# Conditioned recurrent stack: tanh RNN, demodulated projection, GRU, and gated memory layer

A Trainium2 kernel in raw Bass, and a series of changes to it. Each change is traced through the code, then its result is given.

The kernel keeps all T time steps of `X` in SBUF and rewrites them in place through three software-pipelined passes named `rnn`, `modulate` and `gates`. The first and last four steps of each pass are unrolled in Python, and a hardware loop of `GROUPS - 2` trips covers the rest, four steps per trip. The tensor engine does transposes and matmuls into eight PSUM banks, the scalar engine applies biases and activation functions, and the vector and pool engines do elementwise work, staging and most of the fp16 hi/lo splits. In `gates`, each weight and activation is a scaled pair of fp16 tensors, and `product` adds three of the four cross products in fp32. Counting semaphores, most of whose targets come from the step through `n(k)`, order every exchange between engines.

## The inputs

The reference program's inputs, by name, type and shape:

~~~text
x: float32 [128, 64, 256]
cond_1024: float32 [128, 256]
L0_cond_Wx: float32 [256, 256]
L0_cond_Wh: float32 [256, 256]
L0_cond_b: float32 [256]
L1_cond_weight: float32 [1, 256, 256, 1]
L2_cond_Wz: float32 [512, 256]
L2_cond_bz: float32 [256]
L2_cond_Wr: float32 [512, 256]
L2_cond_br: float32 [256]
L2_cond_Wh: float32 [512, 256]
L2_cond_bh: float32 [256]
L2_cond_Wp: float32 [256, 256]
L2_cond_bp: float32 [256]
L3_cond_w_W: float32 [512, 512]
L3_cond_w_b: float32 [512]
L3_cond_wx_W: float32 [256, 256]
L3_cond_wx_b: float32 [256]
L3_cond_wh_W: float32 [256, 256]
L3_cond_wh_b: float32 [256]
~~~

## The kernel

This version passes the check below.

~~~python
import concourse.bass as bass
from concourse import mybir
from concourse.alu_op_type import AluOpType as ALU
from contextlib import ExitStack
F32 = mybir.dt.float32
F16 = mybir.dt.float16
I32 = mybir.dt.int32
ACT = mybir.ActivationFunctionType
AX = mybir.AxisListType.X
P = 128
D = 256
KC = D // P
UNROLL = 4
class Count:
    def __init__(self, eng, first):
        self.eng, self.first, self.known = eng, first, {}
    def __call__(self, k):
        if isinstance(self.first, int):
            return self.first + k
        if k not in self.known:
            self.known[k] = self.eng.snap(self.first + k)
        return self.known[k]
def build_kernel(nc, a, out):
    B, T, _ = a["x"].shape
    L = T * D // D
    assert B == P and T % UNROLL == 0 and a["x"].shape[2] == D
    GROUPS = T // UNROLL
    W_EXP, A_EXP = 14, 9
    CW = KC * D
    Z0, R0, C0, G0, P0, MX0, MH0, CHUNKS = 0, 2, 4, 6, 10, 11, 12, 14
    XMAX, HMAX = CHUNKS, CHUNKS + 1
    SZ, SR, SC, SG, SP, SM, SA = range(7)
    NS = 7
    ctx = ExitStack()
    with ctx:
        def sb(name, shape, dt=F32):
            return ctx.enter_context(nc.sbuf_tensor(name, shape, dt))
        def sem(name):
            return ctx.enter_context(nc.semaphore(name))
        X = sb("X", [P, T * D])
        X_il = X[:, :].rearrange("p (i l) -> p i l", l=L)
        stage = sb("stage", [P, 2, D])
        xT = sb("xT", [P, 2, KC, B])
        ident = sb("ident", [P, P])
        ones = sb("ones", [P, D])
        cond = sb("cond", [P, D])
        condT = sb("condT", [P, KC, B])
        condT2 = sb("condT2", [P, KC, B])
        wx0 = sb("wx0", [P, KC, D])
        wh0 = sb("wh0", [P, KC, D])
        b0 = sb("b0", [P, KC])
        h0T = sb("h0T", [P, 2, KC, B])
        w1 = sb("w1", [P, KC, D])
        w1T = sb("w1T", [P, KC, D])
        w1T2 = sb("w1T2", [P, KC, D])
        norm_v = sb("norm_v", [P, D])
        norm_s = sb("norm_s", [P, D])
        norm_r = sb("norm_r", [P, D])
        norm_q = sb("norm_q", [P, D])
        gain = sb("gain", [P, D])
        ey = sb("ey", [P, 2, D])
        eyT = sb("eyT", [P, 2, KC, B])
        mod = sb("mod", [P, 2, D])
        W = sb("W", [P, CHUNKS * CW])
        W_hi = sb("W_hi", [P, CHUNKS * CW], F16)
        W_lo = sb("W_lo", [P, CHUNKS * CW], F16)
        bz = sb("bz", [P, KC])
        br = sb("br", [P, KC])
        bc = sb("bc", [P, KC])
        bp = sb("bp", [P, KC])
        bg = sb("bg", [P, 2 * KC])
        bx = sb("bx", [P, KC])
        bm = sb("bm", [P, KC])
        bm_s = sb("bm_s", [P, KC])
        xmax = sb("xmax", [P, T])
        peak = sb("peak", [P, CHUNKS + 2])
        peak_all = sb("peak_all", [P, CHUNKS + 2])
        top = sb("top", [P, NS])
        power = sb("power", [P, NS])
        scale = sb("scale", [P, NS])
        undo = sb("undo", [P, NS])
        undo_sum = sb("undo_sum", [P, NS])
        scale_m = sb("scale_m", [P, 1])
        chunk_scale = sb("chunk_scale", [P, CHUNKS])
        x2T = sb("x2T", [P, 2, KC * B])
        x2_hi = sb("x2_hi", [P, KC * B], F16)
        x2_lo = sb("x2_lo", [P, KC * B], F16)
        rT = sb("rT", [P, KC * B])
        zT = sb("zT", [P, KC * B])
        cT = sb("cT", [P, KC * B])
        rh = sb("rh", [P, KC * B])
        rh_hi = sb("rh_hi", [P, KC * B], F16)
        rh_lo = sb("rh_lo", [P, KC * B], F16)
        zh = sb("zh", [P, KC * B])
        keep = sb("keep", [P, KC * B])
        zc = sb("zc", [P, KC * B])
        h2 = sb("h2", [P, 2, KC * B])
        h2p = sb("h2p", [P, KC * B])
        pT = sb("pT", [P, KC * B])
        h2_hi = sb("h2_hi", [P, KC * B], F16)
        h2_lo = sb("h2_lo", [P, KC * B], F16)
        x3T = sb("x3T", [P, UNROLL, KC * B])
        x3_hi = sb("x3_hi", [P, KC * B], F16)
        x3_lo = sb("x3_lo", [P, KC * B], F16)
        hidT = sb("hidT", [P, KC * B])
        outT = sb("outT", [P, KC * B])
        one_o = sb("one_o", [P, KC * B])
        oh = sb("oh", [P, KC * B])
        mem_h = sb("mem_h", [P, KC * B])
        mem = sb("mem", [P, KC * B])
        mT = sb("mT", [P, KC * B])
        om = sb("om", [P, KC * B])
        h3 = sb("h3", [P, 2, KC * B])
        h3_hi = sb("h3_hi", [P, KC * B], F16)
        h3_lo = sb("h3_lo", [P, KC * B], F16)
        x4T = sb("x4T", [P, 2, KC * B])
        banks = [ctx.enter_context(nc.psum_tensor(f"bank{i}", [P, 512], F32)) for i in range(8)]
        pre = banks[0:2]
        tin = banks[2:4]
        tout = banks[4:6]
        setup_ps = banks[6:8]
        mod_ps = banks[4:6]
        R_ps, Z_ps, C_ps, HID_ps, OUT_ps, M_ps, XIN_ps, XOUT_ps = banks
        x_loaded = sem("x_loaded")
        small_loaded = sem("small_loaded")
        w1_loaded = sem("w1_loaded")
        weights_loaded = sem("weights_loaded")
        ident_zero = sem("ident_zero")
        ident_ready = sem("ident_ready")
        pad_ready = sem("pad_ready")
        ones_ready = sem("ones_ready")
        staged = sem("staged")
        x_transposed = sem("x_transposed")
        xT_ready = sem("xT_ready")
        cond_transposed = sem("cond_transposed")
        condT_ready = sem("condT_ready")
        rnn_sum = sem("rnn_sum")
        rnn_h = [sem(f"rnn_h{k}") for k in range(KC)]
        h_transposed = sem("h_transposed")
        x1_ready = sem("x1_ready")
        w1_transposed = sem("w1_transposed")
        w1T_ready = sem("w1T_ready")
        norm_sum = sem("norm_sum")
        norm_root = sem("norm_root")
        setup_step = sem("setup_step")
        peaks_ready = sem("peaks_ready")
        peaks_shared = sem("peaks_shared")
        scales_ready = sem("scales_ready")
        w_scaled = sem("w_scaled")
        w_hi_ready = sem("w_hi_ready")
        w_lo_ready = sem("w_lo_ready")
        ey_ready = sem("ey_ready")
        e_transposed = sem("e_transposed")
        eyT_ready = sem("eyT_ready")
        mod_sum = sem("mod_sum")
        mod_ready = sem("mod_ready")
        x2_nat = sem("x2_nat")
        staged2 = sem("staged2")
        x2_transposed = sem("x2_transposed")
        x2T_ready = sem("x2T_ready")
        x2_hi_ready = sem("x2_hi_ready")
        x2_split = sem("x2_split")
        r_sum = sem("r_sum")
        z_sum = sem("z_sum")
        c_sum = sem("c_sum")
        p_sum = sem("p_sum")
        r_ready = sem("r_ready")
        z_ready = sem("z_ready")
        c_ready = sem("c_ready")
        p_ready = sem("p_ready")
        rh_ready = sem("rh_ready")
        rh_hi_ready = sem("rh_hi_ready")
        rh_split = sem("rh_split")
        zh_ready = sem("zh_ready")
        keep_ready = sem("keep_ready")
        zc_ready = sem("zc_ready")
        h2_ready = sem("h2_ready")
        h2_hi_ready = sem("h2_hi_ready")
        h2_split_p = sem("h2_split_p")
        h2p_ready = sem("h2p_ready")
        h2_next = sem("h2_next")
        x3_ready = sem("x3_ready")
        x3_hi_ready = sem("x3_hi_ready")
        x3_split = sem("x3_split")
        hid_sum = sem("hid_sum")
        out_sum = sem("out_sum")
        mem_sum = sem("mem_sum")
        hid_ready = sem("hid_ready")
        out_ready = sem("out_ready")
        mem_h_ready = sem("mem_h_ready")
        mem_ready = sem("mem_ready")
        m_ready = sem("m_ready")
        oh_ready = sem("oh_ready")
        om_ready = sem("om_ready")
        h3_ready = sem("h3_ready")
        h3_hi_ready = sem("h3_hi_ready")
        h3_split = sem("h3_split")
        x4_ready = sem("x4_ready")
        x4_transposed = sem("x4_transposed")
        x4_nat = sem("x4_nat")
        stored = sem("stored")
        state_ready = sem("state_ready")
        def valid(t, off=0):
            return t is None or 0 <= t + off < T
        block = ctx.enter_context(nc.Block())
        @block.sync
        def _(sp):
            GC = UNROLL * D
            xv = a["x"].rearrange("b t d -> b (t d)")
            ov = out.rearrange("b t d -> b (t d)")
            sp.dma_start(X[:, 0:GC], xv[:, 0:GC]).then_inc(x_loaded, 16)
            with sp.Fori(1, GROUPS) as g:
                sp.wait_ge(x_loaded, g * 16)
                sp.dma_start(X[:, bass.ds(g * GC, GC)], xv[:, bass.ds(g * GC, GC)]).then_inc(x_loaded, 16)
            sp.wait_ge(x4_nat, UNROLL)
            sp.dma_start(ov[:, 0:GC], X[:, 0:GC]).then_inc(stored, 16)
            with sp.Fori(1, GROUPS) as g:
                sp.wait_ge(x4_nat, g * UNROLL + UNROLL)
                sp.dma_start(ov[:, bass.ds(g * GC, GC)], X[:, bass.ds(g * GC, GC)]).then_inc(stored, 16)
            sp.wait_ge(stored, 16 * GROUPS)
        @block.gpsimd
        def _(pool):
            pool.memset(ident[:, :], 0.0).then_inc(ident_zero, 1)
            pool.memset(W[:, (CHUNKS - 1) * CW:], 0.0).then_inc(pad_ready, 1)
            pool.memset(ones[:, :], 1.0).then_inc(ones_ready, 1)
            pool.wait_ge(ident_zero, 1)
            pool.affine_select(out=ident[:, :], in_=ident[:, :], compare_op=ALU.not_equal, fill=1.0,
                               base=0, pattern=[[-1, P]], channel_multiplier=1).then_inc(ident_ready, 1)
            def rnn(t, j, n, pos):
                if valid(t, 3):
                    s = (j + 3) % 2
                    if t is None or t + 3 >= 2:
                        pool.wait_ge(x_transposed, n(2))
                    if (j + 3) % UNROLL == 0:
                        if t is None:
                            pool.wait_ge(x_loaded, (pos + 3) * (16 // UNROLL) + 16)
                        else:
                            pool.wait_ge(x_loaded, 16 * ((t + 3) // UNROLL + 1))
                    pool.tensor_tensor(stage[:, s, :], X[:, bass.ds((pos + 3) * D, D)], ones[:, :],
                                       ALU.mult).then_inc(staged, 1)
            pool.wait_ge(ones_ready, 1)
            for t in range(-3, UNROLL):
                rnn(t, t % UNROLL, lambda k, t=t: t + k, t)
            with pool.Fori(1, GROUPS - 1) as i:
                base = Count(pool, i * UNROLL)
                for j in range(UNROLL):
                    rnn(None, j, lambda k, j=j: base(j + k), i * UNROLL + j)
            for t in range(T - UNROLL, T):
                rnn(t, t % UNROLL, lambda k, t=t: t + k, t)
            pool.wait_ge(peaks_ready, 1)
            pool.partition_all_reduce(peak_all[:, :], peak[:, :], P, bass.bass_isa.ReduceOp.max
                                      ).then_inc(peaks_shared, 1)
            def modulate(t, j, n, pos):
                if valid(t, 2):
                    if t is None or t >= 0:
                        pool.wait_ge(e_transposed, n(1))
                    pool.tensor_tensor(ey[:, j % 2, :], X_il[:, :, bass.ds(pos + 2, 1)], cond[:, :],
                                       ALU.mult).then_inc(ey_ready, 1)
            pool.wait_ge(x1_ready, T)
            pool.wait_ge(small_loaded, 64)
            for t in range(-2, UNROLL):
                modulate(t, t % UNROLL, lambda k, t=t: t + k, t)
            with pool.Fori(1, GROUPS - 1) as i:
                base = Count(pool, i * UNROLL)
                for j in range(UNROLL):
                    modulate(None, j, lambda k, j=j: base(j + k), i * UNROLL + j)
            for t in range(T - UNROLL, T):
                modulate(t, t % UNROLL, lambda k, t=t: t + k, t)
            def gates(t, j, n, pos):
                if valid(t, 2):
                    if t is None or t >= 0:
                        pool.wait_ge(x2_transposed, n(1))
                    pool.tensor_tensor(stage[:, j % 2, :], X[:, bass.ds((pos + 2) * D, D)], ones[:, :],
                                       ALU.mult).then_inc(staged2, 1)
                if valid(t, -2):
                    pool.wait_ge(out_ready, n(-1))
                    pool.tensor_tensor(oh[:, :], outT[:, :], h3[:, (j + 1) % 2, :], ALU.mult)
                    pool.tensor_scalar(one_o[:, :], outT[:, :], -1.0, 1.0, ALU.mult, ALU.add
                                       ).then_inc(oh_ready, 1)
                if valid(t):
                    h = h2p[:, :] if j == 0 and (t is None or t > 0) else h2[:, (j + 1) % 2, :]
                    pool.wait_ge(z_ready, n(1))
                    pool.tensor_tensor(zh[:, :], zT[:, :], h, ALU.mult).then_inc(zh_ready, 1)
                    pool.wait_ge(zh_ready, n(1))
                    pool.tensor_tensor(keep[:, :], h, zh[:, :], ALU.subtract).then_inc(keep_ready, 1)
                if valid(t, -2):
                    pool.wait_ge(h3_ready, n(-1))
                    if t is None or t >= 4:
                        pool.wait_ge(x4_transposed, n(-3))
                    pool.tensor_tensor(x4T[:, j % 2, :], x3T[:, (j + 2) % UNROLL, :], h3[:, j % 2, :],
                                       ALU.add).then_inc(x4_ready, 1)
                if valid(t):
                    pool.wait_ge(h2_ready, n(1))
                    pool.tensor_tensor(x3T[:, j, :], x2T[:, j % 2, :], h2[:, j % 2, :], ALU.add
                                       ).then_inc(x3_ready, 1)
                    pool.wait_ge(x3_hi_ready, n(1))
                    pool.tensor_tensor(x3_lo[:, :], x3T[:, j, :], x3_hi[:, :], ALU.subtract
                                       ).then_inc(x3_split, 1)
            pool.wait_ge(x2_nat, L)
            pool.wait_ge(state_ready, 1)
            for t in range(-2, UNROLL):
                gates(t, t % UNROLL, lambda k, t=t: t + k, t)
            with pool.Fori(1, GROUPS - 1) as i:
                base = Count(pool, i * UNROLL)
                for j in range(UNROLL):
                    gates(None, j, lambda k, j=j: base(j + k), i * UNROLL + j)
            for t in range(T - UNROLL, T + 4):
                gates(t, t % UNROLL, lambda k, t=t: t + k, t)
        @block.scalar
        def _(act):
            def cols(v, width):
                return v.rearrange("(c p) n -> p c n", p=P), width
            def bias(dst, src):
                act.dma_start(dst[:, :], src.rearrange("(c p) -> p c", p=P),
                              allow_slow_non_contiguous=True).then_inc(weights_loaded, 16)
            act.dma_start(wx0[:, :, :], a["L0_cond_Wx"].rearrange("(c p) n -> p c n", p=P)).then_inc(small_loaded, 16)
            act.dma_start(cond[:, :], a["cond_1024"]).then_inc(small_loaded, 16)
            act.dma_start(wh0[:, :, :], a["L0_cond_Wh"].rearrange("(c p) n -> p c n", p=P)).then_inc(small_loaded, 16)
            act.dma_start(b0[:, :], a["L0_cond_b"].rearrange("(c p) -> p c", p=P),
                          allow_slow_non_contiguous=True).then_inc(small_loaded, 16)
            act.dma_start(w1[:, :, :], a["L1_cond_weight"].rearrange("e (c p) i f -> p c (e i f)", p=P)
                          ).then_inc(w1_loaded, 16)
            for first, name, n in ((Z0, "L2_cond_Wz", 2), (R0, "L2_cond_Wr", 2), (C0, "L2_cond_Wh", 2),
                                   (G0, "L3_cond_w_W", 4), (P0, "L2_cond_Wp", 1), (MX0, "L3_cond_wx_W", 1),
                                   (MH0, "L3_cond_wh_W", 1)):
                src = a[name].rearrange("(c p) n -> p c n", p=P)
                act.dma_start(W[:, first * CW:(first + n) * CW].rearrange("p (c n) -> p c n", n=src.shape[2]),
                              src).then_inc(weights_loaded, 16)
            for dst, name in ((bz, "L2_cond_bz"), (br, "L2_cond_br"), (bc, "L2_cond_bh"), (bp, "L2_cond_bp"),
                              (bg, "L3_cond_w_b"), (bx, "L3_cond_wx_b"), (bm, "L3_cond_wh_b")):
                bias(dst, a[name])
            def rnn(t, j, n, pos):
                if valid(t):
                    act.wait_ge(rnn_sum, n(1))
                    for f in range(KC):
                        nc.scalar.activation(h0T[:, j % 2, f, :], pre[j % 2][:, f * B:(f + 1) * B], ACT.Tanh,
                                             bias=b0[:, f:f + 1]).then_inc(rnn_h[f], 1)
            act.wait_ge(small_loaded, 64)
            for t in range(UNROLL):
                rnn(t, t % UNROLL, lambda k, t=t: t + k, t)
            act.wait_ge(setup_step, 1)
            nc.scalar.activation(norm_s[:, :], norm_v[:, :], ACT.Sqrt).then_inc(norm_root, 1)
            with act.Fori(1, GROUPS - 1) as i:
                base = Count(act, i * UNROLL)
                for j in range(UNROLL):
                    rnn(None, j, lambda k, j=j: base(j + k), i * UNROLL + j)
            for t in range(T - UNROLL, T):
                rnn(t, t % UNROLL, lambda k, t=t: t + k, t)
            def modulate(t, j, n, pos):
                if valid(t, 2):
                    act.wait_ge(e_transposed, n(3))
                    nc.scalar.activation(eyT[:, j % 2, :, :].rearrange("p c b -> p (c b)"),
                                         tin[j % 2][:, 0:KC * B], ACT.Copy).then_inc(eyT_ready, 1)
            for t in range(-2, UNROLL):
                modulate(t, t % UNROLL, lambda k, t=t: t + k, t)
            act.wait_ge(scales_ready, 1)
            act.wait_ge(weights_loaded, 16 * 14)
            with act.Fori(1, GROUPS - 1) as i:
                base = Count(act, i * UNROLL)
                done = act.snap(i)
                for j in range(UNROLL):
                    modulate(None, j, lambda k, j=j: base(j + k), i * UNROLL + j)
                    chunk = W[:, bass.ds(i * CW - CW, CW)]
                    if j == 0:
                        nc.scalar.activation(chunk, chunk, ACT.Copy,
                                             scale=chunk_scale[:, bass.ds(i - 1, 1)]).then_inc(w_scaled, 1)
                    if j == 2:
                        act.wait_ge(w_scaled, done)
                        nc.scalar.activation(W_hi[:, bass.ds(i * CW - CW, CW)], chunk, ACT.Copy
                                             ).then_inc(w_hi_ready, 1)
            for t in range(T - UNROLL, T):
                modulate(t, t % UNROLL, lambda k, t=t: t + k, t)
            def gate(dst, src, func, column, b, ready):
                for f in range(KC):
                    last = nc.scalar.activation(dst[:, f * B:(f + 1) * B], src[:, f * B:(f + 1) * B], func,
                                                bias=b[:, f:f + 1], scale=undo_sum[:, column:column + 1])
                last.then_inc(ready, 1)
            def gates(t, j, n, pos):
                if valid(t):
                    act.wait_ge(r_sum, n(1))
                    gate(rT, R_ps, ACT.Sigmoid, SR, br, r_ready)
                if valid(t, -2):
                    act.wait_ge(mem_ready, n(-1))
                    gate(mT, mem, ACT.Tanh, SM, bx, m_ready)
                if valid(t):
                    act.wait_ge(z_sum, n(1))
                    gate(zT, Z_ps, ACT.Sigmoid, SZ, bz, z_ready)
                if valid(t, 1):
                    act.wait_ge(x2_transposed, n(2))
                    if t is None or t >= 1:
                        act.wait_ge(x3_ready, n(0))
                    nc.scalar.activation(x2T[:, (j + 1) % 2, :], XIN_ps[:, 0:KC * B], ACT.Copy,
                                         scale=scale[:, SA:SA + 1]).then_inc(x2T_ready, 1)
                if valid(t, -4):
                    act.wait_ge(x4_transposed, n(-3))
                    nc.scalar.activation(X[:, bass.ds((pos - 4) * D, D)], XOUT_ps[:, 0:D], ACT.Copy,
                                         scale=undo[:, SA:SA + 1]).then_inc(x4_nat, 1)
                if valid(t):
                    act.wait_ge(c_sum, n(1))
                    gate(cT, C_ps, ACT.Tanh, SC, bc, c_ready)
                if valid(t, -1):
                    act.wait_ge(hid_sum, n(0))
                    gate(hidT, HID_ps, ACT.Sigmoid, SG, bg, hid_ready)
                if valid(t) and j == UNROLL - 1 and (t is None or t < T - 1):
                    act.wait_ge(p_sum, (pos + 1) // UNROLL if t is not None else group(pos))
                    gate(pT, R_ps[:, KC * B:], ACT.Tanh, SP, bp, p_ready)
                if valid(t, -1):
                    act.wait_ge(out_sum, n(0))
                    gate(outT, OUT_ps, ACT.Sigmoid, SG, bg[:, KC:], out_ready)
            for t in range(-2, UNROLL):
                group = None
                gates(t, t % UNROLL, lambda k, t=t: t + k, t)
            with act.Fori(1, GROUPS - 1) as i:
                base = Count(act, i * UNROLL)
                nth = act.snap(i + 1)
                group = lambda pos: nth
                for j in range(UNROLL):
                    gates(None, j, lambda k, j=j: base(j + k), i * UNROLL + j)
            for t in range(T - UNROLL, T + 4):
                gates(t, t % UNROLL, lambda k, t=t: t + k, t)
        @block.vector
        def _(dve):
            dve.wait_ge(cond_transposed, 1)
            nc.vector.tensor_copy(condT[:, :, :].rearrange("p c b -> p (c b)"), setup_ps[0][:, 0:KC * B]
                                  ).then_inc(condT_ready, 1)
            def rnn(t, j, n, pos):
                if valid(t, 2):
                    dve.wait_ge(x_transposed, n(3))
                    nc.vector.tensor_copy(xT[:, j % 2, :, :].rearrange("p c b -> p (c b)"),
                                          tin[j % 2][:, 0:KC * B]).then_inc(xT_ready, 1)
                if valid(t, -1):
                    dve.wait_ge(h_transposed, n(0))
                    x1 = X[:, bass.ds((pos - 1) * D, D)]
                    nc.vector.tensor_tensor(x1, tout[(j + 1) % 2][:, 0:D], x1, ALU.add).then_inc(x1_ready, 1)
                if valid(t, -2):
                    dve.wait_ge(x1_ready, n(-1))
                    nc.vector.tensor_reduce(xmax[:, bass.ds(pos - 2, 1)], X[:, bass.ds((pos - 2) * D, D)],
                                            AX, ALU.max, apply_absolute_value=True)
            for t in range(-2, UNROLL):
                rnn(t, t % UNROLL, lambda k, t=t: t + k, t)
            chain = [0]
            def link(ins):
                chain[0] += 1
                ins.then_inc(setup_step, 1)
                dve.wait_ge(setup_step, chain[0])
            dve.wait_ge(w1_transposed, 1)
            nc.vector.tensor_copy(w1T[:, :, :].rearrange("p c o -> p (c o)"), setup_ps[1][:, 0:CW]
                                  ).then_inc(w1T_ready, 1)
            dve.wait_ge(w1T_ready, 1)
            nc.vector.tensor_tensor(w1T2[:, :, :].rearrange("p c o -> p (c o)"),
                                    w1T[:, :, :].rearrange("p c o -> p (c o)"),
                                    w1T[:, :, :].rearrange("p c o -> p (c o)"), ALU.mult)
            nc.vector.tensor_tensor(condT2[:, :, :].rearrange("p c b -> p (c b)"),
                                    condT[:, :, :].rearrange("p c b -> p (c b)"),
                                    condT[:, :, :].rearrange("p c b -> p (c b)"), ALU.mult
                                    ).then_inc(w1T_ready, 1)
            dve.wait_ge(norm_sum, 1)
            link(nc.vector.tensor_scalar(norm_v[:, :], setup_ps[0][:, 0:D], 1.0 / D, 1e-8, ALU.mult, ALU.add))
            dve.wait_ge(norm_root, 1)
            link(nc.vector.reciprocal(norm_r[:, :], norm_s[:, :]))
            link(nc.vector.tensor_tensor(norm_q[:, :], norm_r[:, :], norm_r[:, :], ALU.mult))
            link(nc.vector.tensor_tensor(norm_q[:, :], norm_q[:, :], norm_v[:, :], ALU.mult))
            link(nc.vector.tensor_scalar(norm_q[:, :], norm_q[:, :], -0.5, 1.5, ALU.mult, ALU.add))
            link(nc.vector.tensor_tensor(gain[:, :], norm_r[:, :], norm_q[:, :], ALU.mult))
            link(nc.vector.tensor_scalar(gain[:, :], gain[:, :], float(D) ** -0.5, None, ALU.mult))
            dve.wait_ge(weights_loaded, 16 * 14)
            dve.wait_ge(pad_ready, 1)
            with dve.Fori(1, GROUPS - 1) as i:
                base = Count(dve, i * UNROLL)
                for j in range(UNROLL):
                    rnn(None, j, lambda k, j=j: base(j + k), i * UNROLL + j)
                nc.vector.tensor_reduce(peak[:, bass.ds(i - 1, 1)], W[:, bass.ds(i * CW - CW, CW)], AX, ALU.max,
                                        apply_absolute_value=True)
            for t in range(T - UNROLL, T + 2):
                rnn(t, t % UNROLL, lambda k, t=t: t + k, t)
            link(nc.vector.tensor_reduce(peak[:, HMAX:HMAX + 1], cond[:, :], AX, ALU.max,
                                         apply_absolute_value=True))
            nc.vector.tensor_reduce(peak[:, XMAX:XMAX + 1], xmax[:, :], AX, ALU.max).then_inc(peaks_ready, 1)
            dve.wait_ge(peaks_shared, 1)
            pk = peak_all
            def widest(column, first, count):
                return nc.vector.tensor_reduce(top[:, column:column + 1], pk[:, first:first + count], AX, ALU.max)
            widest(SZ, Z0, 2)
            widest(SR, R0, 2)
            widest(SC, C0, 2)
            widest(SG, G0, 4)
            widest(SP, P0, 1)
            widest(SM, MX0, 2)
            link(widest(SA, XMAX, 2))
            nc.vector.tensor_scalar(top[:, 0:SA], top[:, 0:SA], 2.0 ** -100, None, ALU.max)
            link(nc.vector.tensor_scalar(top[:, SA:NS], top[:, SA:NS], 1.0, None, ALU.max))
            link(nc.vector.tensor_scalar(power[:, :].bitcast(I32), top[:, :].bitcast(I32), 0x7F800000, None,
                                         ALU.bitwise_and))
            for lo_, hi_, e in ((0, SA, W_EXP), (SA, NS, A_EXP)):
                nc.vector.tensor_scalar(scale[:, lo_:hi_].bitcast(I32), power[:, lo_:hi_].bitcast(I32), -1.0,
                                        float((254 + e) << 23), ALU.mult, ALU.add)
                last = nc.vector.tensor_scalar(undo[:, lo_:hi_], power[:, lo_:hi_], 2.0 ** -e, None, ALU.mult)
            link(last)
            for c0, n, s in ((Z0, 2, SZ), (R0, 2, SR), (C0, 2, SC), (G0, 4, SG), (P0, 1, SP), (MX0, 3, SM)):
                nc.vector.tensor_copy(chunk_scale[:, c0:c0 + n], scale[:, s:s + 1].to_broadcast([P, n]))
            nc.vector.tensor_scalar(undo_sum[:, :], undo[:, :], undo[:, SA:SA + 1], None, ALU.mult)
            link(nc.vector.tensor_scalar(scale_m[:, :], scale[:, SM:SM + 1], scale[:, SA:SA + 1], None, ALU.mult))
            nc.vector.tensor_scalar(bm_s[:, :], bm[:, :], scale_m[:, :], None, ALU.mult).then_inc(scales_ready, 1)
            def modulate(t, j, n, pos):
                if valid(t):
                    dve.wait_ge(mod_sum, n(1))
                    if t is None or t >= 2:
                        dve.wait_ge(x2_nat, n(-1))
                    nc.vector.tensor_tensor(mod[:, j % 2, :], mod_ps[j % 2][:, 0:D], gain[:, :], ALU.mult
                                            ).then_inc(mod_ready, 1)
                if valid(t, -1):
                    dve.wait_ge(mod_ready, n(0))
                    x2 = X_il[:, :, bass.ds(pos - 1, 1)]
                    nc.vector.tensor_tensor(x2, mod[:, (j + 1) % 2, :], x2, ALU.add).then_inc(x2_nat, 1)
            for t in range(UNROLL):
                modulate(t, t % UNROLL, lambda k, t=t: t + k, t)
            with dve.Fori(1, GROUPS - 1) as i:
                base = Count(dve, i * UNROLL)
                chunks = dve.snap(i)
                for j in range(UNROLL):
                    modulate(None, j, lambda k, j=j: base(j + k), i * UNROLL + j)
                dve.wait_ge(w_hi_ready, chunks)
                nc.vector.tensor_tensor(W_lo[:, bass.ds(i * CW - CW, CW)], W[:, bass.ds(i * CW - CW, CW)],
                                        W_hi[:, bass.ds(i * CW - CW, CW)], ALU.subtract).then_inc(w_lo_ready, 1)
            for dst in (h2, h3):
                last = nc.vector.tensor_scalar(dst[:, 1, :], condT[:, :, :].rearrange("p c b -> p (c b)"),
                                               scale[:, SA:SA + 1], None, ALU.mult)
            link(last)
            nc.vector.tensor_copy(h2_hi[:, :], h2[:, 1, :])
            link(nc.vector.tensor_copy(h3_hi[:, :], h3[:, 1, :]))
            nc.vector.tensor_tensor(h2_lo[:, :], h2[:, 1, :], h2_hi[:, :], ALU.subtract).then_inc(h2_next, 1)
            nc.vector.tensor_tensor(h3_lo[:, :], h3[:, 1, :], h3_hi[:, :], ALU.subtract).then_inc(h3_split, 1)
            link(nc.vector.memset(h2p[:, :], 0.0))
            nc.vector.memset(zc[:, :], 0.0).then_inc(state_ready, 1)
            for t in range(T - UNROLL, T + 1):
                modulate(t, t % UNROLL, lambda k, t=t: t + k, t)
            def gates(t, j, n, pos):
                if valid(t):
                    h = h2p[:, :] if j == 0 and (t is None or t > 0) else h2[:, (j + 1) % 2, :]
                    dve.wait_ge(r_ready, n(1))
                    nc.vector.tensor_tensor(rh[:, :], rT[:, :], h, ALU.mult).then_inc(rh_ready, 1)
                    dve.wait_ge(rh_ready, n(1))
                    nc.vector.tensor_copy(rh_hi[:, :], rh[:, :]).then_inc(rh_hi_ready, 1)
                    dve.wait_ge(rh_hi_ready, n(1))
                    nc.vector.tensor_tensor(rh_lo[:, :], rh[:, :], rh_hi[:, :], ALU.subtract
                                            ).then_inc(rh_split, 1)
                if valid(t, -2):
                    dve.wait_ge(m_ready, n(-1))
                    dve.wait_ge(oh_ready, n(-1))
                    nc.vector.scalar_tensor_tensor(om[:, :], mT[:, :], scale[:, SA:SA + 1], one_o[:, :],
                                                   ALU.mult, ALU.mult).then_inc(om_ready, 1)
                if valid(t, 1):
                    dve.wait_ge(x2T_ready, n(2))
                    if t is None or t >= 0:
                        dve.wait_ge(r_sum, n(1))
                    nc.vector.tensor_copy(x2_hi[:, :], x2T[:, (j + 1) % 2, :]).then_inc(x2_hi_ready, 1)
                if valid(t, -2):
                    dve.wait_ge(om_ready, n(-1))
                    nc.vector.tensor_tensor(h3[:, j % 2, :], om[:, :], oh[:, :], ALU.add).then_inc(h3_ready, 1)
                if valid(t, 1):
                    dve.wait_ge(x2_hi_ready, n(2))
                    nc.vector.tensor_tensor(x2_lo[:, :], x2T[:, (j + 1) % 2, :], x2_hi[:, :], ALU.subtract
                                            ).then_inc(x2_split, 1)
                if valid(t, -2):
                    dve.wait_ge(h3_ready, n(-1))
                    nc.vector.tensor_copy(h3_hi[:, :], h3[:, j % 2, :]).then_inc(h3_hi_ready, 1)
                    dve.wait_ge(h3_hi_ready, n(-1))
                    nc.vector.tensor_tensor(h3_lo[:, :], h3[:, j % 2, :], h3_hi[:, :], ALU.subtract
                                            ).then_inc(h3_split, 1)
                if valid(t):
                    dve.wait_ge(c_ready, n(1))
                    nc.vector.scalar_tensor_tensor(zc[:, :], cT[:, :], scale[:, SA:SA + 1], zT[:, :],
                                                   ALU.mult, ALU.mult).then_inc(zc_ready, 1)
                    dve.wait_ge(keep_ready, n(1))
                    dve.wait_ge(zc_ready, n(1))
                    nc.vector.tensor_tensor(h2[:, j % 2, :], zc[:, :], keep[:, :], ALU.add).then_inc(h2_ready, 1)
                    if t is None or t < T - 1:
                        dve.wait_ge(h2_ready, n(1))
                        nc.vector.tensor_copy(h2_hi[:, :], h2[:, j % 2, :]).then_inc(h2_hi_ready, 1)
                        dve.wait_ge(h2_hi_ready, pairs(t, j, pos))
                        nc.vector.tensor_tensor(h2_lo[:, :], h2[:, j % 2, :], h2_hi[:, :], ALU.subtract
                                                ).then_inc(h2_split_p if j == UNROLL - 1 else h2_next, 1)
                if valid(t) and j == UNROLL - 1 and (t is None or t < T - 1):
                    dve.wait_ge(p_ready, nth(t, pos))
                    nc.vector.tensor_scalar(h2p[:, :], pT[:, :], scale[:, SA:SA + 1], None, ALU.mult
                                            ).then_inc(h2p_ready, 1)
                    dve.wait_ge(h2p_ready, nth(t, pos))
                    nc.vector.tensor_copy(h2_hi[:, :], h2p[:, :]).then_inc(h2_hi_ready, 1)
                    dve.wait_ge(h2_hi_ready, pairs(t, j, pos, 1))
                    nc.vector.tensor_tensor(h2_lo[:, :], h2p[:, :], h2_hi[:, :], ALU.subtract
                                            ).then_inc(h2_next, 1)
                if valid(t):
                    dve.wait_ge(x3_ready, n(1))
                    nc.vector.tensor_copy(x3_hi[:, :], x3T[:, j, :]).then_inc(x3_hi_ready, 1)
                if valid(t, -1):
                    dve.wait_ge(mem_sum, n(0))
                    dve.wait_ge(hid_ready, n(0))
                    for f in range(KC):
                        at = slice(f * B, (f + 1) * B)
                        last = nc.vector.scalar_tensor_tensor(mem_h[:, at], M_ps[:, KC * B + f * B:KC * B + (f + 1) * B],
                                                              bm_s[:, f:f + 1], hidT[:, at], ALU.add, ALU.mult)
                    last.then_inc(mem_h_ready, 1)
                    dve.wait_ge(mem_h_ready, n(0))
                    nc.vector.tensor_tensor(mem[:, :], M_ps[:, 0:KC * B], mem_h[:, :], ALU.add
                                            ).then_inc(mem_ready, 1)
            known = {}
            def nth(t, pos):
                return (t + 1) // UNROLL if t is not None else known["nth"]
            def pairs(t, j, pos, more=0):
                if t is not None:
                    return t // UNROLL * (UNROLL + 1) + j + 1 + more
                if j + more not in known:
                    known[j + more] = dve.snap(known["i"] * (UNROLL + 1) + (j + more + 1))
                return known[j + more]
            for t in range(-2, UNROLL):
                gates(t, t % UNROLL, lambda k, t=t: t + k, t)
            with dve.Fori(1, GROUPS - 1) as i:
                base = Count(dve, i * UNROLL)
                known.clear()
                known["i"] = i
                known["nth"] = dve.snap(i + 1)
                for j in range(UNROLL):
                    gates(None, j, lambda k, j=j: base(j + k), i * UNROLL + j)
            for t in range(T - UNROLL, T + 4):
                gates(t, t % UNROLL, lambda k, t=t: t + k, t)
        @block.tensor
        def _(pe):
            def mm(dst, lhsT, rhs, start=False):
                return nc.tensor.matmul(dst, lhsT, rhs, start=start, stop=True, skip_group_check=True)
            def transposed(dst, src):
                for c in range(KC):
                    last = nc.tensor.transpose(dst[:, c * P:(c + 1) * P], src[:, c * P:(c + 1) * P], ident[:, :])
                return last
            pe.wait_ge(ident_ready, 1)
            pe.wait_ge(small_loaded, 64)
            transposed(setup_ps[0], cond).then_inc(cond_transposed, 1)
            def rnn(t, j, n, pos):
                if valid(t):
                    for k in range(KC):
                        if t == 0:
                            pe.wait_ge(condT_ready, 1)
                            h = condT[:, k, :]
                        else:
                            pe.wait_ge(rnn_h[k], n(0))
                            h = h0T[:, (j + 1) % 2, k, :]
                        for f in range(KC):
                            last = mm(pre[j % 2][:, f * B:(f + 1) * B], wh0[:, k, f * P:(f + 1) * P], h)
                    last.then_inc(rnn_sum, 1)
                if valid(t, 1):
                    pe.wait_ge(xT_ready, n(2))
                    for k in range(KC):
                        for f in range(KC):
                            mm(pre[(j + 1) % 2][:, f * B:(f + 1) * B], wx0[:, k, f * P:(f + 1) * P],
                               xT[:, (j + 1) % 2, k, :], start=(k == 0 and f == 0))
                if valid(t, 2):
                    pe.wait_ge(staged, n(3))
                    if t is None or t >= 0:
                        pe.wait_ge(xT_ready, n(1))
                    transposed(tin[j % 2], stage[:, j % 2, :]).then_inc(x_transposed, 1)
                if valid(t, -1):
                    if t == T:
                        for k in range(KC):
                            pe.wait_ge(rnn_h[k], T)
                    if t is None or t >= 3:
                        pe.wait_ge(x1_ready, n(-2))
                    transposed(tout[(j + 1) % 2], h0T[:, (j + 1) % 2, :, :].rearrange("p c b -> p (c b)")
                               ).then_inc(h_transposed, 1)
            for t in range(-2, UNROLL):
                rnn(t, t % UNROLL, lambda k, t=t: t + k, t)
            pe.wait_ge(w1_loaded, 16)
            for c in range(KC):
                for o in range(KC):
                    last = nc.tensor.transpose(setup_ps[1][:, c * D + o * P:c * D + (o + 1) * P],
                                               w1[:, o, c * P:(c + 1) * P], ident[:, :])
            last.then_inc(w1_transposed, 1)
            pe.wait_ge(w1T_ready, 2)
            for k in range(KC):
                last = mm(setup_ps[0][:, 0:D], condT2[:, k, :], w1T2[:, k, :], start=(k == 0))
            last.then_inc(norm_sum, 1)
            with pe.Fori(1, GROUPS - 1) as i:
                base = Count(pe, i * UNROLL)
                for j in range(UNROLL):
                    rnn(None, j, lambda k, j=j: base(j + k), i * UNROLL + j)
            for t in range(T - UNROLL, T + 1):
                rnn(t, t % UNROLL, lambda k, t=t: t + k, t)
            def modulate(t, j, n, pos):
                if valid(t):
                    pe.wait_ge(eyT_ready, n(1))
                    if t is None or t >= 2:
                        pe.wait_ge(mod_ready, n(-1))
                    for k in range(KC):
                        last = mm(mod_ps[j % 2][:, 0:D], eyT[:, j % 2, k, :], w1T[:, k, :], start=(k == 0))
                    last.then_inc(mod_sum, 1)
                if valid(t, 2):
                    pe.wait_ge(ey_ready, n(3))
                    if t is None or t >= 0:
                        pe.wait_ge(eyT_ready, n(1))
                    transposed(tin[j % 2], ey[:, j % 2, :]).then_inc(e_transposed, 1)
            for t in range(-2, UNROLL):
                modulate(t, t % UNROLL, lambda k, t=t: t + k, t)
            with pe.Fori(1, GROUPS - 1) as i:
                base = Count(pe, i * UNROLL)
                for j in range(UNROLL):
                    modulate(None, j, lambda k, j=j: base(j + k), i * UNROLL + j)
            for t in range(T - UNROLL, T):
                modulate(t, t % UNROLL, lambda k, t=t: t + k, t)
            def product(dst, w_at, x_hi, x_lo, begins=False):
                first = begins
                for k in range(KC):
                    for f in range(KC):
                        c = w_at(k, f)
                        for w in (W_hi, W_lo):
                            mm(dst[:, f * B:(f + 1) * B], w[:, c:c + P], x_hi[:, k * B:(k + 1) * B], first)
                            first = False
                for k in range(KC):
                    for f in range(KC):
                        c = w_at(k, f)
                        last = mm(dst[:, f * B:(f + 1) * B], W_hi[:, c:c + P], x_lo[:, k * B:(k + 1) * B])
                return last
            def block_at(chunk):
                return lambda k, f: chunk * CW + k * D + f * P
            def fused_at(half, part):
                return lambda k, f: (G0 + 2 * half + k) * CW + part * D + f * P
            def gates(t, j, n, pos):
                if valid(t):
                    pe.wait_ge(h2_next, n(1))
                    product(R_ps, block_at(R0 + 1), h2_hi, h2_lo).then_inc(r_sum, 1)
                    product(Z_ps, block_at(Z0 + 1), h2_hi, h2_lo).then_inc(z_sum, 1)
                if valid(t, -1):
                    pe.wait_ge(x3_split, n(0))
                    if t is None or t >= 2:
                        pe.wait_ge(mem_ready, n(-1))
                    product(M_ps, block_at(MX0), x3_hi, x3_lo, True)
                    if t is None or t >= 2:
                        pe.wait_ge(hid_ready, n(-1))
                    product(HID_ps, fused_at(0, 0), x3_hi, x3_lo, True)
                    if t is None or t >= 2:
                        pe.wait_ge(out_ready, n(-1))
                    product(OUT_ps, fused_at(0, 1), x3_hi, x3_lo, True)
                if valid(t):
                    pe.wait_ge(rh_split, n(1))
                    product(C_ps, block_at(C0 + 1), rh_hi, rh_lo).then_inc(c_sum, 1)
                if valid(t, -1):
                    pe.wait_ge(h3_split, n(0))
                    product(HID_ps, fused_at(1, 0), h3_hi, h3_lo).then_inc(hid_sum, 1)
                    product(M_ps[:, KC * B:], block_at(MH0), h3_hi, h3_lo).then_inc(mem_sum, 1)
                    product(OUT_ps, fused_at(1, 1), h3_hi, h3_lo).then_inc(out_sum, 1)
                if valid(t, 2):
                    pe.wait_ge(staged2, n(3))
                    if t is None or t >= -1:
                        pe.wait_ge(x2T_ready, n(2))
                    transposed(XIN_ps, stage[:, j % 2, :]).then_inc(x2_transposed, 1)
                if valid(t, -3):
                    pe.wait_ge(x4_ready, n(-2))
                    if t is None or t >= 4:
                        pe.wait_ge(x4_nat, n(-3))
                    transposed(XOUT_ps, x4T[:, (j + 1) % 2, :]).then_inc(x4_transposed, 1)
                if valid(t) and j == UNROLL - 1 and (t is None or t < T - 1):
                    pe.wait_ge(h2_split_p, nth(t))
                    product(R_ps[:, KC * B:], block_at(P0), h2_hi, h2_lo, True).then_inc(p_sum, 1)
                if valid(t, 1):
                    pe.wait_ge(x2_split, n(2))
                    if t is None or t >= 0:
                        pe.wait_ge(z_ready, n(1))
                    product(Z_ps, block_at(Z0), x2_hi, x2_lo, True)
                    if t is None or t >= 0:
                        pe.wait_ge(c_ready, n(1))
                    product(C_ps, block_at(C0), x2_hi, x2_lo, True)
                    if t is None or t >= 0:
                        pe.wait_ge(r_ready, n(1))
                    if j == UNROLL - 1 and (t is None or t >= 0):
                        pe.wait_ge(p_ready, nth(t))
                    product(R_ps, block_at(R0), x2_hi, x2_lo, True)
            known = {}
            def nth(t):
                return (t + 1) // UNROLL if t is not None else known["nth"]
            pe.wait_ge(w_lo_ready, CHUNKS)
            pe.wait_ge(mod_ready, L)
            for t in range(-2, UNROLL):
                gates(t, t % UNROLL, lambda k, t=t: t + k, t)
            with pe.Fori(1, GROUPS - 1) as i:
                base = Count(pe, i * UNROLL)
                known["nth"] = pe.snap(i + 1)
                for j in range(UNROLL):
                    gates(None, j, lambda k, j=j: base(j + k), i * UNROLL + j)
            for t in range(T - UNROLL, T + 4):
                gates(t, t % UNROLL, lambda k, t=t: t + k, t)
_INS = ["x", "cond_1024", "L0_cond_Wx", "L0_cond_Wh", "L0_cond_b", "L1_cond_weight", "L2_cond_Wz", "L2_cond_bz",
        "L2_cond_Wr", "L2_cond_br", "L2_cond_Wh", "L2_cond_bh", "L2_cond_Wp", "L2_cond_bp", "L3_cond_w_W",
        "L3_cond_w_b", "L3_cond_wx_W", "L3_cond_wx_b", "L3_cond_wh_W", "L3_cond_wh_b"]
def kernel(**inputs):
    import numpy as np
    import concourse.bacc as bacc
    from concourse.bass_utils import run_bass_kernel_spmd
    nc = bacc.Bacc("TRN2", target_bir_lowering=False, num_devices=1)
    arrays, aps = {}, {}
    for name in _INS:
        arr = np.ascontiguousarray(inputs[name])
        arrays[f"in_{name}"] = arr
        aps[name] = nc.dram_tensor(f"in_{name}", arr.shape, mybir.dt.from_np(arr.dtype), kind="ExternalInput").ap()
    out = nc.dram_tensor("out_x", arrays["in_x"].shape, F32, kind="ExternalOutput").ap()
    build_kernel(nc, aps, out)
    r = run_bass_kernel_spmd(nc, [arrays], core_ids=[0])
    return r.results[0]["out_x"]
~~~

## The check

Each version is built for the chip and then run in the instruction-level simulator with its race detector on. The run must end, and the outputs must be finite and agree with the reference within bounds. A version can fail by a data race (a PSUM bank conflict among them), a semaphore race, a deadlock, NaN or inf, wrong values, a read of memory that it has not written, or a refusal by the build. The simulator fills memory that was never written with NaN and refuses most reads of bytes that still belong to an earlier tile.

## Change 1, to the kernel above

~~~diff
--- before.py
+++ after.py
@@ -270,12 +270,14 @@
                 if valid(t, 2):
                     if t is None or t >= 0:
                         pool.wait_ge(x2_transposed, n(1))
-                    pool.tensor_tensor(stage[:, j % 2, :], X[:, bass.ds((pos + 2) * D, D)], ones[:, :],
+                    pool.tensor_scalar(stage[:, j % 2, :], X[:, bass.ds((pos + 2) * D, D)], 1.0, None,
                                        ALU.mult).then_inc(staged2, 1)
                 if valid(t, -2):
                     pool.wait_ge(out_ready, n(-1))
-                    pool.tensor_tensor(oh[:, :], outT[:, :], h3[:, (j + 1) % 2, :], ALU.mult)
-                    pool.tensor_scalar(one_o[:, :], outT[:, :], -1.0, 1.0, ALU.mult, ALU.add
+                    pool.tensor_scalar(one_o[:, :], outT[:, :], -1.0, 1.0, ALU.mult, ALU.add)
+                    if t is None or t >= 3:
+                        pool.wait_ge(h3_ready, n(-2))
+                    pool.tensor_tensor(oh[:, :], outT[:, :], h3[:, (j + 1) % 2, :], ALU.mult
                                        ).then_inc(oh_ready, 1)
                 if valid(t):
                     h = h2p[:, :] if j == 0 and (t is None or t > 0) else h2[:, (j + 1) % 2, :]
@@ -704,7 +706,7 @@
                     modulate(None, j, lambda k, j=j: base(j + k), i * UNROLL + j)
             for t in range(T - UNROLL, T):
                 modulate(t, t % UNROLL, lambda k, t=t: t + k, t)
-            def product(dst, w_at, x_hi, x_lo, begins=False):
+            def product(dst, w_at, x_hi, x_lo, begins=False, hi_wait=None):
                 first = begins
                 for k in range(KC):
                     for f in range(KC):
@@ -736,7 +738,7 @@
                     product(HID_ps, fused_at(0, 0), x3_hi, x3_lo, True)
                     if t is None or t >= 2:
                         pe.wait_ge(out_ready, n(-1))
-                    product(OUT_ps, fused_at(0, 1), x3_hi, x3_lo, True)
+                    last_x = product(OUT_ps, fused_at(0, 1), x3_hi, x3_lo, True)
                 if valid(t):
                     pe.wait_ge(rh_split, n(1))
                     product(C_ps, block_at(C0 + 1), rh_hi, rh_lo).then_inc(c_sum, 1)
~~~

The change stages `X` in the pool's `gates` with a `tensor_scalar`, computes `one_o` before `oh`, adds a wait on `h3_ready`, moves the `oh_ready` increment to `oh`, and adds an unused argument and name. Two things are to be checked: whether `oh_ready` still covers the writes of both `one_o` and `oh`, and whether `h3_ready` can reach `n(-2)` at that point.

The vector engine waits for `oh_ready` at `n(-1)`, then reads `one_o` for `om` and `oh` for `h3`. The pool now issues `one_o` first, and `oh` carries the increment. The Trainium skill's GPSIMD page says that a core starts an instruction after finishing its share of the one before, and that completion needs all eight cores. Completion of `oh` therefore covers `one_o`. Calls from t = 2 raise it once each, giving t - 1 after call t, which is `n(-1)`.

The vector engine raises `h3_ready` once per call from t = 2, so its call t - 1 brings t - 2, which is `n(-2)`. The wait on `out_ready` already implies this: `out_sum` of call t - 1 follows `h3_split` at t - 1, raised after that call's `om` and `h3`. The same chain frees `one_o` for rewriting. At t = 2 the guard skips the wait, and slot 1 of `h3` was set before `state_ready`.

The staging multiply by 1.0 keeps its value, its wait on `x2_transposed` and its `staged2` increment.

Verdict: it passes the check.

Result: the version passed the check.

## Change 2, to the kernel above

~~~diff
--- before.py
+++ after.py
@@ -621,7 +621,7 @@
                 known["nth"] = dve.snap(i + 1)
                 for j in range(UNROLL):
                     gates(None, j, lambda k, j=j: base(j + k), i * UNROLL + j)
-            for t in range(T - UNROLL, T + 4):
+            for t in range(T - UNROLL, T + 3):
                 gates(t, t % UNROLL, lambda k, t=t: t + k, t)
         @block.tensor
         def _(pe):
@@ -705,17 +705,12 @@
             for t in range(T - UNROLL, T):
                 modulate(t, t % UNROLL, lambda k, t=t: t + k, t)
             def product(dst, w_at, x_hi, x_lo, begins=False):
-                first = begins
                 for k in range(KC):
                     for f in range(KC):
-                        c = w_at(k, f)
-                        for w in (W_hi, W_lo):
-                            mm(dst[:, f * B:(f + 1) * B], w[:, c:c + P], x_hi[:, k * B:(k + 1) * B], first)
-                            first = False
-                for k in range(KC):
-                    for f in range(KC):
-                        c = w_at(k, f)
-                        last = mm(dst[:, f * B:(f + 1) * B], W_hi[:, c:c + P], x_lo[:, k * B:(k + 1) * B])
+                        c, at = w_at(k, f), slice(k * B, (k + 1) * B)
+                        for w, x in ((W_hi, x_hi), (W_hi, x_lo), (W_lo, x_hi)):
+                            last = mm(dst[:, f * B:(f + 1) * B], w[:, c:c + P], x[:, at], begins)
+                            begins = False
                 return last
             def block_at(chunk):
                 return lambda k, f: chunk * CW + k * D + f * P
~~~

The change ends the vector engine's last `gates` loop one step earlier and has `product` issue its three matmuls per block together, the `x_lo` one second. Two things are to be checked: whether vector `gates` has no work or increment left at `t = T + 3`, and whether `begins` marks only the first matmul of each `product`, so that every later one overwrites or accumulates as intended.

Every branch of the vector engine's `gates` stands under `valid(t)`, `valid(t, 1)`, `valid(t, -1)` or `valid(t, -2)`. At t = T + 3 the smallest index tested is T + 1, which is not below T, so all four are false. The last instructions belong to t = T + 1, where `valid(t, -2)` tests T - 1. The dropped step held no work and no increment.

Each `product` issues 2 x 2 x 3 = 12 matmuls, and `begins` turns False after the first. The Trainium skill's PSUM page says that a starting matmul clears the written-bits of its whole bank on the quadrants it writes; later ones overwrite where the bit is clear and add where it is set. With `begins`, the first matmul of each `f` overwrites its 128 columns and the other ten add. The `MH0` half of `M_ps` likewise overwrites first, because the `MX0` product cleared the bank.

Reading `x_lo` second is safe: `h2_next`, `x2_split`, `x3_split`, `rh_split`, `h3_split` and `h2_split_p` are raised by the low-half subtract. Matmuls complete in program order, so an increment on `last` covers all twelve.

Verdict: it passes the check.

Result: the version passed the check.

## Change 3, to the kernel above

This one passes the check and is taken as given; later changes start from it.

~~~diff
--- before.py
+++ after.py
@@ -704,7 +704,7 @@
                     modulate(None, j, lambda k, j=j: base(j + k), i * UNROLL + j)
             for t in range(T - UNROLL, T):
                 modulate(t, t % UNROLL, lambda k, t=t: t + k, t)
-            def product(dst, w_at, x_hi, x_lo, begins=False):
+            def product(dst, w_at, x_hi, x_lo, begins=False, hi_wait=None):
                 first = begins
                 for k in range(KC):
                     for f in range(KC):
@@ -736,7 +736,7 @@
                     product(HID_ps, fused_at(0, 0), x3_hi, x3_lo, True)
                     if t is None or t >= 2:
                         pe.wait_ge(out_ready, n(-1))
-                    product(OUT_ps, fused_at(0, 1), x3_hi, x3_lo, True)
+                    last_x = product(OUT_ps, fused_at(0, 1), x3_hi, x3_lo, True)
                 if valid(t):
                     pe.wait_ge(rh_split, n(1))
                     product(C_ps, block_at(C0 + 1), rh_hi, rh_lo).then_inc(c_sum, 1)
~~~

## Change 4, on top of change 3

~~~diff
--- before.py
+++ after.py
@@ -285,14 +285,14 @@
                     pool.tensor_tensor(keep[:, :], h, zh[:, :], ALU.subtract).then_inc(keep_ready, 1)
                 if valid(t, -2):
                     pool.wait_ge(h3_ready, n(-1))
-                    if t is None or t >= 4:
-                        pool.wait_ge(x4_transposed, n(-3))
                     pool.tensor_tensor(x4T[:, j % 2, :], x3T[:, (j + 2) % UNROLL, :], h3[:, j % 2, :],
                                        ALU.add).then_inc(x4_ready, 1)
                 if valid(t):
                     pool.wait_ge(h2_ready, n(1))
                     pool.tensor_tensor(x3T[:, j, :], x2T[:, j % 2, :], h2[:, j % 2, :], ALU.add
                                        ).then_inc(x3_ready, 1)
+                    pool.wait_ge(x3_ready, n(1))
+                    pool.tensor_scalar(x3_hi[:, :], x3T[:, j, :], 1.0, None, ALU.mult).then_inc(x3_hi_ready, 1)
                     pool.wait_ge(x3_hi_ready, n(1))
                     pool.tensor_tensor(x3_lo[:, :], x3T[:, j, :], x3_hi[:, :], ALU.subtract
                                        ).then_inc(x3_split, 1)
~~~

The change removes the pool's wait on `x4_transposed` before it writes `x4T` and adds a pool `tensor_scalar` that writes `x3_hi` and increments `x3_hi_ready`. Two things are to be checked: whether each `x4T` slot is rewritten only after the transpose into `XOUT_ps` has read it, and whether writes of `x3_hi` are ordered across engines and `x3_hi_ready` counts match their waits.

The pool's call t rewrites the `x4T` slot that the tensor engine transposes in call t - 1. For t < T the pool has already passed `pool.wait_ge(z_ready, n(1))`. That needs `z_sum` from the `Z_ps` product of call t, behind the transpose in matmul order, so the read is finished. At t = T and t = T + 1 `valid(t)` is false and that chain is missing. `h3_ready` there traces back to `mem_sum` and `out_sum`, both raised ahead of the transpose, so these two rewrites are unordered. This fault lies at the tail.

Step t = 0 fails earlier. The vector engine still runs `nc.vector.tensor_copy(x3_hi[:, :], x3T[:, j, :]).then_inc(x3_hi_ready, 1)` after waiting for `x3_ready` at 1. The pool's new `tensor_scalar` also waits for `x3_ready` at 1, then writes the same 256 columns of `x3_hi`. Neither write waits for the other.

The counts do not separate them either. `x3_hi_ready` rises by two per step while the wait asks for t + 1, so at t = 1 step 0 has already supplied the 2. The two writes of `x3_hi` race.

Verdict: it fails with a data race.

Result: the version failed with a data race.

~~~text
RaceCondition: Single-core race (core 0)
WRITE(x3_hi) without proper synchronization with prior op WRITE(x3_hi) which is DVE instruction #404, but this WRITE is only synchronized with DVE instructions through #401.
Prior Instruction I-1320 : DVE TensorCopy wait:S[x3_ready]>=1 out=[dt.float16@x3_hi_set:[[256, 128], [1, 256]]] in=[dt.float32@x3T_set:[[1024, 128], [1, 256]]]  update:S[x3_hi_ready]++1
Current Instruction I-248 :  PL TensorScalarPtr wait:S[x3_ready]>=1 out=[dt.float16@x3_hi_set:[[256, 128], [1, 256]]] in=[dt.float32@x3T_set:[[1024, 128], [1, 256]], 1] op0=AluOpType.mult reverse0=False op1=AluOpType.bypass reverse1=False apply_transpose=False is_tensor_scalar_addr=False is_scalar_tensor_tensor=False is_tensor_tensor_scan=False negate_second_output=False  update:S[x3_hi_ready]++1
~~~
